# Spacing of the Pool engine's indirect DMAs in the scatter and result loops

A Trainium2 kernel in raw Bass, reviewed for correctness before it was run.

## The reference

~~~python
import numpy as np
import jax
import jax.numpy as jnp
def _softmax(x, axis=-1):
    return jax.nn.softmax(x, axis=axis)
def _gelu(x):
    return jax.nn.gelu(x, approximate=True)
def _silu(x):
    return jax.nn.silu(x)
def _sigmoid(x):
    return jax.nn.sigmoid(x)
def _layernorm(x, axis=-1, eps=1e-05):
    m = jnp.mean(x, axis=axis, keepdims=True)
    v = jnp.var(x, axis=axis, keepdims=True)
    return (x - m) / jnp.sqrt(v + eps)
def _scatter_add(tgt, idx, src, axis=0):
    return tgt.at[idx].add(src)
def _segment_sum(src, seg, n):
    return jax.ops.segment_sum(src, seg, n)
kernel_name = 'mk_seq_postln_d1_jaxref_r8_6c5482'
def setup_inputs(seed: int=0):
    np.random.seed(seed)
    _w = jnp.asarray
    def _L0_attn_setup():
        import jax, jax.numpy as jnp
        import numpy as np
        B, T, C, R = (8, 128, 128, 64)
        EPS = 1e-05
        key = jax.random.key(seed)
        ks = jax.random.split(key, 8)
        x = jax.random.normal(ks[0], (B, T, C), dtype=jnp.float32)
        W_attn = jax.random.normal(ks[1], (3 * C, C), dtype=jnp.float32) * 0.02
        W_proj = jax.random.normal(ks[2], (C, C), dtype=jnp.float32) * 0.02
        lora_attn_A = jax.random.normal(ks[3], (C, R), dtype=jnp.float32) * 0.02
        lora_attn_B = jax.random.normal(ks[4], (R, 3 * C), dtype=jnp.float32) * 0.02
        lora_proj_A = jax.random.normal(ks[5], (C, R), dtype=jnp.float32) * 0.02
        lora_proj_B = jax.random.normal(ks[6], (R, C), dtype=jnp.float32) * 0.02
        bn_gamma = jnp.ones((3 * C,), dtype=jnp.float32)
        bn_beta = jnp.zeros((3 * C,), dtype=jnp.float32)
        return {'x': x, 'W_attn': W_attn, 'W_proj': W_proj, 'lora_attn_A': lora_attn_A, 'lora_attn_B': lora_attn_B, 'lora_proj_A': lora_proj_A, 'lora_proj_B': lora_proj_B, 'bn_gamma': bn_gamma, 'bn_beta': bn_beta}
    _L0_attn_in = _L0_attn_setup()
    def _L0_ffn_setup():
        import jax, jax.numpy as jnp
        import numpy as np
        B, S, D, E, H, K = (4, 256, 128, 8, 512, 2)
        EPS = 1e-06
        def _ln(x, scale, bias):
            m = jnp.mean(x, axis=-1, keepdims=True)
            v = jnp.mean(jnp.square(x - m), axis=-1, keepdims=True)
            return (x - m) * jax.lax.rsqrt(v + EPS) * scale + bias
        key = jax.random.key(seed)
        ks = jax.random.split(key, 4)
        s1 = 1.0 / np.sqrt(D)
        s2 = 1.0 / np.sqrt(H)
        return {'x': jax.random.normal(ks[0], (B, S, D), jnp.float32), 'router_ln_scale': jnp.ones((D,), jnp.float32), 'router_ln_bias': jnp.zeros((D,), jnp.float32), 'router_w': jax.random.normal(ks[1], (E, D), jnp.float32) * s1, 'router_b': jnp.zeros((E,), jnp.float32), 'expert_ln_scale': jnp.ones((E, D), jnp.float32), 'expert_ln_bias': jnp.zeros((E, D), jnp.float32), 'w1': jax.random.normal(ks[2], (E, H, D), jnp.float32) * s1, 'b1': jnp.zeros((E, H), jnp.float32), 'w2': jax.random.normal(ks[3], (E, D, H), jnp.float32) * s2, 'b2': jnp.zeros((E, D), jnp.float32)}
    _L0_ffn_in = _L0_ffn_setup()
    _d = {'L0_attn_x': _L0_attn_in['x'], 'L0_attn_W_attn': _L0_attn_in['W_attn'], 'L0_attn_W_proj': _L0_attn_in['W_proj'], 'L0_attn_lora_attn_A': _L0_attn_in['lora_attn_A'], 'L0_attn_lora_attn_B': _L0_attn_in['lora_attn_B'], 'L0_attn_lora_proj_A': _L0_attn_in['lora_proj_A'], 'L0_attn_lora_proj_B': _L0_attn_in['lora_proj_B'], 'L0_attn_bn_gamma': _L0_attn_in['bn_gamma'], 'L0_attn_bn_beta': _L0_attn_in['bn_beta'], 'L0_ffn_router_ln_scale': _L0_ffn_in['router_ln_scale'], 'L0_ffn_router_ln_bias': _L0_ffn_in['router_ln_bias'], 'L0_ffn_router_w': _L0_ffn_in['router_w'], 'L0_ffn_router_b': _L0_ffn_in['router_b'], 'L0_ffn_expert_ln_scale': _L0_ffn_in['expert_ln_scale'], 'L0_ffn_expert_ln_bias': _L0_ffn_in['expert_ln_bias'], 'L0_ffn_w1': _L0_ffn_in['w1'], 'L0_ffn_b1': _L0_ffn_in['b1'], 'L0_ffn_w2': _L0_ffn_in['w2'], 'L0_ffn_b2': _L0_ffn_in['b2']}
    _x0 = _d['L0_attn_x']
    _d['L0_attn_x'] = jax.random.normal(jax.random.fold_in(jax.random.key(seed), 1), (32, 256, 128), dtype=_x0.dtype)
    del _x0
    return _d
def reference(L0_attn_x, L0_attn_W_attn, L0_attn_W_proj, L0_attn_lora_attn_A, L0_attn_lora_attn_B, L0_attn_lora_proj_A, L0_attn_lora_proj_B, L0_attn_bn_gamma, L0_attn_bn_beta, L0_ffn_router_ln_scale, L0_ffn_router_ln_bias, L0_ffn_router_w, L0_ffn_router_b, L0_ffn_expert_ln_scale, L0_ffn_expert_ln_bias, L0_ffn_w1, L0_ffn_b1, L0_ffn_w2, L0_ffn_b2):
    def _L0_attn_ref(x, W_attn, W_proj, lora_attn_A, lora_attn_B, lora_proj_A, lora_proj_B, bn_gamma, bn_beta):
        import jax, jax.numpy as jnp
        import numpy as np
        B, T, C, R = (8, 128, 128, 64)
        EPS = 1e-05
        Bb, Tt, Cc = x.shape
        Wm_attn = W_attn + (lora_attn_A @ lora_attn_B).reshape(W_attn.shape)
        xa = jnp.einsum('btc,dc->btd', x, Wm_attn)
        mean = xa.mean(axis=(0, 1))
        var = xa.var(axis=(0, 1))
        xa = (xa - mean) * jax.lax.rsqrt(var + EPS) * bn_gamma + bn_beta
        q, k, v = jnp.split(xa, 3, axis=-1)
        scale = 1.0 / jnp.sqrt(jnp.asarray(Cc, dtype=x.dtype))
        att = jnp.einsum('btc,bsc->bts', q, k) * scale
        causal = jnp.tril(jnp.ones((Tt, Tt), dtype=bool))
        att = jnp.where(causal[None, :, :], att, -jnp.inf)
        att = jax.nn.softmax(att, axis=-1)
        y = jnp.einsum('bts,bsc->btc', att, v)
        y = jnp.einsum('btc,dc->btd', y, W_proj)
        Wm_proj = W_proj + (lora_proj_A @ lora_proj_B).reshape(W_proj.shape)
        y = jnp.einsum('btc,dc->btd', y, Wm_proj)
        return y
    def _L0_ffn_ref(x, router_ln_scale, router_ln_bias, router_w, router_b, expert_ln_scale, expert_ln_bias, w1, b1, w2, b2):
        import jax, jax.numpy as jnp
        import numpy as np
        B, S, D, E, H, K = (4, 256, 128, 8, 512, 2)
        EPS = 1e-06
        def _ln(x, scale, bias):
            m = jnp.mean(x, axis=-1, keepdims=True)
            v = jnp.mean(jnp.square(x - m), axis=-1, keepdims=True)
            return (x - m) * jax.lax.rsqrt(v + EPS) * scale + bias
        orig_shape = x.shape
        xf = x.reshape(-1, D)
        T = xf.shape[0]
        logits = _ln(xf, router_ln_scale, router_ln_bias) @ router_w.T + router_b
        probs = jax.nn.softmax(logits, axis=-1)
        topw, topi = jax.lax.top_k(probs, K)
        topw = topw / jnp.sum(topw, axis=-1, keepdims=True)
        gates = jnp.zeros((T, E), xf.dtype).at[jnp.arange(T)[:, None], topi].set(topw)
        def expert(ls, lb, W1, B1, W2, B2):
            h = jax.nn.gelu(_ln(xf, ls, lb) @ W1.T + B1, approximate=False)
            return h @ W2.T + B2
        ys = jax.vmap(expert)(expert_ln_scale, expert_ln_bias, w1, b1, w2, b2)
        out = jnp.einsum('te,etd->td', gates, ys)
        return out.reshape(orig_shape)
    x = L0_attn_x
    x = _layernorm(x + _L0_attn_ref(x, L0_attn_W_attn, L0_attn_W_proj, L0_attn_lora_attn_A, L0_attn_lora_attn_B, L0_attn_lora_proj_A, L0_attn_lora_proj_B, L0_attn_bn_gamma, L0_attn_bn_beta), axis=-1)
    x = _layernorm(x + _L0_ffn_ref(x, L0_ffn_router_ln_scale, L0_ffn_router_ln_bias, L0_ffn_router_w, L0_ffn_router_b, L0_ffn_expert_ln_scale, L0_ffn_expert_ln_bias, L0_ffn_w1, L0_ffn_b1, L0_ffn_w2, L0_ffn_b2), axis=-1)
    return x
_drawn_inputs = setup_inputs
def setup_inputs(seed=0):
    import zlib
    import numpy as np
    out = dict(_drawn_inputs(seed))
    spreads = {'L0_attn_bn_gamma': (1.0, 0.6),
     'L0_attn_bn_beta': (0.0, 0.1),
     'L0_ffn_router_ln_scale': (1.0, 0.2),
     'L0_ffn_router_ln_bias': (0.0, 0.1),
     'L0_ffn_router_b': (0.0, 0.1),
     'L0_ffn_expert_ln_scale': (1.0, 0.2),
     'L0_ffn_expert_ln_bias': (0.0, 0.1),
     'L0_ffn_b1': (0.0, 0.1),
     'L0_ffn_b2': (0.0, 0.1)}
    factors = {'L0_attn_lora_attn_A': 3.675,
     'L0_attn_lora_attn_B': 2.988,
     'L0_attn_lora_proj_A': 4.241,
     'L0_attn_lora_proj_B': 4.139}
    for name, (base, spread) in spreads.items():
        noise = np.random.default_rng([zlib.crc32(name.encode()), seed]).standard_normal(out[name].shape)
        drawn = base * np.exp(spread * noise) if base else spread * noise
        out[name] = jnp.asarray(drawn.astype(out[name].dtype))
    for name, factor in factors.items():
        out[name] = (out[name] * factor).astype(out[name].dtype)
    return out
~~~

## The kernel before

This version passed the check below.

Parts that the change does not touch are left out, as marked.

~~~python
import math
from contextlib import ExitStack
import concourse.bass as bass
from concourse import mybir
F32 = mybir.dt.float32
BF16 = mybir.dt.bfloat16
F16 = mybir.dt.float16
I32 = mybir.dt.int32
U32 = mybir.dt.uint32
ALU = mybir.AluOpType
ACT = mybir.ActivationFunctionType
AXX = mybir.AxisListType.X
P = 128
MASKED = -1e30
EPS_BN = 1e-5
EPS_POST = 1e-5
EPS_FFN = 1e-6
class Progress:
    def __init__(self, eng, sem):
        self.eng, self.sem, self.base, self.n = eng, sem, 0, 0
    def did(self, ins):
        ins.then_inc(self.sem, 1)
        self.n += 1
    def settle(self, at=None):
        self.eng.wait_ge(self.sem, self.base + (self.n if at is None else at))
def wait(eng, sem, value):
    if isinstance(value, int) and value <= 0:
        return
    eng.wait_ge(sem, value)
def run_steps(eng, step, total, unroll, front, back, progress=None, per_loop=0):
# ... lines 31 to 33 left out
    if loops:
        start = progress.n if progress else 0
        with eng.Fori(0, loops) as i:
            if progress:
# ... lines 38 to 40 left out
            if progress:
                assert progress.n - start == per_loop, (progress.n - start, per_loop)
        if progress:
            progress.base, progress.n = 0, start + loops * per_loop
    for k in range(front + loops * unroll, total):
        step(k, k % unroll, k // unroll, k)
def build(nc, x, x_t, wide, low, r_b, w1_t, b1_rows, w2_t, b2, out):
    NB, T, C = x.shape
    _, E, H = w1_t.shape
    R = low.shape[0]
    HC = H // P
    NTOK = NB * T
    NT = NTOK // P
    TPB = T // P
    CAP = NTOK + P
    DUMMY = E * CAP
    NB0 = 18
    NTILE0 = 2 * NB0 * TPB - (E - 1)
    NTILE = 2 * NT + E - 1
    N_LEFT = 2 * (E - 1)
    PARTS = (E + 1, 2 * E + 1)
    NPART = PARTS[1]
    assert C == P and TPB == 2
    assert NTILE0 <= P and NTILE - NTILE0 <= P
    W = P + 4
    DATA, FIRST, TOK, MEAN, ROOT, ROOT0 = E, E + P, E + P + 1, E + P + 2, E + P + 3, E + P + 4
    XW = ROOT0 + 1
    VW = E + P
    queue = nc.dram_tensor("queue", [DUMMY + E * P, W], F32, kind="Internal").ap()
    N_PADS = 2 * E * P
    ybuf = nc.dram_tensor("ybuf", [2 * NTOK + N_PADS, P], F32, kind="Internal").ap()
    with ExitStack() as ctx:
        def sb(name, shape, dt=F32):
            return ctx.enter_context(nc.sbuf_tensor(name, shape, dt))
        def sem(name):
            return ctx.enter_context(nc.semaphore(name))
        bank = [ctx.enter_context(nc.psum_tensor(f"bank{i}", [P, 512], F32)) for i in range(8)]
# ... lines 78 to 84 left out
        def carver(region):
            used = [0]
            def carve(shape):
# ... lines 88 to 90 left out
                used[0] += n
                assert used[0] <= region.shape[1]
                names = "abcd"[:len(shape) - 1]
                return region[:, at:at + n].rearrange(f"p ({' '.join(names)}) -> p {' '.join(names)}",
# ... lines 95 to 110 left out
        N_SMALL, N_WARM = 3, 7
# ... lines 112 to 114 left out
        CH = 4
        NCH = NT // CH
        pad_rows = sb("pad_rows", [P, E, W])
        s_x = [sem(f"s_x{c}") for c in range(NCH)]
        XT_B = 4
# ... lines 120 to 138 left out
        cov = sb("cov", [P, P + 1])
        scr3 = sb("scr3", [P, 3, P])
        bn = sb("bn", [P, 5, 3])
        MSQ, SCALE, MEAN_Y, SQ, SHIFT = range(5)
# ... lines 143 to 150 left out
        MT = sb("MT", [P, P])
# ... lines 152 to 168 left out
        def fold_bank(e):
            return bank[(6, 4, 5)[e] if e < W1_FIRST else 6]
        s_w1 = [sem(f"s_w1_{n}") for n in range(-(-E // 3))]
        s_w2, s_wt, s_wc, s_dl, s_fl, s_b1s = [sem(n) for n in ("s_w2", "s_wt", "s_wc", "s_dl", "s_fl", "s_b1s")]
        U = 4
# ... lines 174 to 181 left out
        SCAT = 16 * 2 * TPB
# ... lines 183 to 188 left out
        pos_i = sb("pos_i", [P, NB, TPB, 2], I32)
        (s_z, s_v, s_zs, s_vs, s_sc, s_mx, s_p, s_pt, s_pts, s_y, s_oh, s_rk, s_pos, s_mv6, s_ln, s_rr, s_ge,
         s_yr) = [sem(n) for n in (
            "s_z", "s_v", "s_zs", "s_vs", "s_sc", "s_mx", "s_p", "s_pt", "s_pts", "s_y", "s_oh", "s_rk",
            "s_pos", "s_mv6", "s_ln", "s_rr", "s_ge", "s_yr")]
        s_scat = [sem("s_scat0"), sem("s_scat1")]
# ... lines 195 to 197 left out
        FULL, UP, ALL = range(3)
        tiles_i, tiles_s = sb("tiles_i", [P, 3, E], I32), sb("tiles_s", [P, 3, E], I32)
        tiles = sb("tiles", [P, 3, E])
        reach, used = sb("reach", [P, E + 1]), sb("used", [P, E])
        count = sb("count", [P, 2, E])
# ... lines 203 to 223 left out
        PROLOGUE, EARLY = 3, (1, 2)
        FOLD_AT = 6
        PE_STEP_AT_TILE = {0: NB + 2, 2: NB + 3}
        DVE_STEP_AT_TILE = {0: NB + 2, 2: NB + 3}
        COUNT0 = NB0 + 3
        LATE_GE = 2
        s_padd = sem("s_padd")
        XR, YR, IR = 4, 32, 64
# ... lines 232 to 234 left out
        hs = late([P, 2, HC, P])
        ysb = late([P, YR, P])
        yrow = sb("yrow", [P, IR], I32)
        s_xg = [sem(f"s_xg{i}") for i in range(XR)]
        s_yo = [sem(f"s_yo{i}") for i in range(YR)]
        s_ix, s_xn = sem("s_ix"), sem("s_xn")
        s_gt, s_gts, s_w1s, s_h, s_hs, s_yy, s_ys = [sem(n) for n in (
            "s_gt", "s_gts", "s_w1s", "s_h", "s_hs", "s_yy", "s_ys")]
        LAG = N_LEFT + 7
        FIN = 17
        assert LAG + 2 * FIN + 2 <= NTILE - NTILE0 and FIN <= NB0
        UF = 6
        in_w1r = carver(w1r[:].rearrange("p e h -> p (e h)"))
# ... lines 248 to 252 left out
        UNITS = [(FIN,)] + [(n, n + 1) for n in range(FIN + 1, NB, 2)]
        BANKS = (6, 7, 0, 1, 2, 3, 4, 5)
        N_LATE = NB - FIN
        assert len(UNITS) == len(BANKS) and [n for unit in UNITS for n in unit] == list(range(FIN, NB))
        POOL_UNITS = 5
        N_OWN = 13
        diag = sb("diag", [P, N_OWN, TPB, 2, P])
        diag_more = fold_l[:].rearrange("p (n t k) c -> p n t k c", t=TPB, k=2)
        def diag_of(n):
            return diag[:, n - FIN] if n < FIN + N_OWN else diag_more[:, n - FIN - N_OWN]
        DIAG_AT = 42
        yb_w1 = carver(w1T[:].rearrange("p e h -> p (e h)"))([P, 8, TPB, 2, P])
        def yb_late(n):
            if n == FIN:
                return yb_last[:, 0]
            m = n - FIN - 1
            return yb_w1[:, m] if m < 8 else yb_last[:, 1] if m == 8 else yb[:, m - 9]
        def acc(u):
            n_tiles = len(UNITS[u]) * TPB
# ... lines 272 to 295 left out
        def _(sp):
# ... lines 297 to 317 left out
            def load_rows(j, slot):
# ... lines 319 to 321 left out
                sp.dma_start(xg[:, slot], queue[bass.ds(row, P), :]).then_inc(s_xg[slot], 16)
            sp.wait_ge(s_scat[0], SCAT * NB0)
            sp.wait_ge(s_tab, 1)
            sp.wait_ge(s_sc, NB)
            EARLY_T = 33
# ... lines 327 to 329 left out
                    sp.wait_ge(s_pad, 1)
                    sp.wait_ge(s_pad2, 1)
                    pad(j - (EARLY_T - E))
            run_steps(sp, lambda n, q, use, known: load_rows(n + EARLY_T, (q + EARLY_T) % XR), NTILE0 - EARLY_T, XR, 0, 0)
            def load_y(n):
                wait(sp, s_comb, n - UF + 1)
                sp.dma_start(yb[:, n % UF].rearrange("p t k c -> p t (k c)"), y_v[n]).then_inc(s_yb[n % UF], 16)
            def load_unit(u):
                for n in UNITS[u]:
                    sp.dma_start(yb_late(n).rearrange("p t k c -> p t (k c)"), y_v[n]).then_inc(s_yl[u], 16)
            def store(n):
                sp.wait_ge(s_os, n + 1)
                sp.dma_start(out_v[n], x_all[:, n * TPB:(n + 1) * TPB, DATA:DATA + P]).then_inc(s_out, 16)
            def results_written(n_tiles):
                for j in range(n_tiles - YR, n_tiles):
                    sp.wait_ge(s_yo[j % YR], 16 * (j // YR + 1))
            sp.wait_ge(s_scat[1], SCAT * (NB - NB0))
            sp.wait_ge(s_padd, 16 * E)
            sp.wait_ge(s_tab, 2)
            STORE_LAG, stored = 6, 0
            for i in range(NTILE - NTILE0):
                j = NTILE0 + i
                load_rows(j, j % XR)
                n, second = divmod(i - LAG, 2)
                if i == LAG:
                    results_written(NTILE0 + N_LEFT)
                if i >= LAG and not second and n < FIN:
                    load_y(n)
                if second and 0 <= n - STORE_LAG < FIN - 2:
                    store(n - STORE_LAG)
                    stored = n - STORE_LAG + 1
            assert FIN + 1 == NB0
            load_unit(0)
            while stored < FIN - 2:
                store(stored)
                stored += 1
            sp.wait_ge(s_w1s, NTILE)
            sp.wait_ge(s_comb, FIN)
            results_written(NTILE)
            for u in range(1, len(UNITS)):
                load_unit(u)
            for n in range(stored, NB):
                store(n)
            sp.wait_ge(s_out, 16 * NB)
        @block.gpsimd
        def _(pool):
            pg = Progress(pool, s_pool)
            pool.memset(warm[:], 0.0).then_inc(s_warm, 1)
            pool.memset(x_all[:, :, FIRST:FIRST + 1], 1.0).then_inc(s_one, 1)
            pg.did(pool.memset(ones[:], 1.0))
            pg.did(pool.memset(ones_b[:], 1.0))
            pg.did(pool.memset(ones_h[:], 1.0))
            pg.did(pool.memset(cv3[:], 0.0))
            pg.did(pool.iota(base_h[:], [[0, TPB], [CAP // P, E]], base=0, channel_multiplier=0,
                             allow_small_or_imprecise_dtypes=True))
            pg.did(pool.memset(own[:], 0.0))
            pg.did(pool.memset(one_col[:], 1.0))
            pg.did(pool.memset(zero_col[:], 0.0))
            pg.did(pool.memset(mask_b[:], 0.0))
            pg.did(pool.iota(iota_e[:], [[1, E]], base=0, channel_multiplier=0, allow_small_or_imprecise_dtypes=True))
            pg.did(pool.iota(g_iota[:], [[1, NPART]], base=1, channel_multiplier=0,
                             allow_small_or_imprecise_dtypes=True))
            for g in range(2):
                pg.did(pool.iota(look[:, g, 1, 0:PARTS[g] - 1], [[0, g + 1], [1, E]], base=0, channel_multiplier=0,
                                 allow_small_or_imprecise_dtypes=True))
                pg.did(pool.memset(look[:, g, 1, PARTS[g] - 1:PARTS[g]], E - 1.0))
                pg.did(pool.memset(base[:, g, PARTS[g] - 1:PARTS[g]], float(DUMMY)))
                pg.did(pool.memset(start[:, g, 0:1], float(g * NTILE0)))
            pg.did(pool.memset(neg_half[:], -0.5))
            pg.did(pool.iota(x_all[:, :, TOK], [[2 * P, NT]], base=0, channel_multiplier=2,
                             allow_small_or_imprecise_dtypes=True))
            pg.did(pool.memset(e_col[:], math.e))
            pg.did(pool.memset(eps_0[:], EPS_POST))
            pg.did(pool.memset(eps_1[:], EPS_POST * EPS_FFN))
            pg.did(pool.iota(j_iota[:], [[NTILE0, 2]], base=0, channel_multiplier=1, allow_small_or_imprecise_dtypes=True))
            pg.did(pool.iota(part[:], [[0, 1]], base=0, channel_multiplier=1, allow_small_or_imprecise_dtypes=True))
            pg.did(pool.iota(base[:, 0, 0:E], [[CAP, E]], base=0, channel_multiplier=0,
                             allow_small_or_imprecise_dtypes=True))
            pg.settle()
            pg.did(pool.affine_select(out=ident[:], in_=ones[:], pattern=[[-1, P]], compare_op=ALU.is_equal,
                                      fill=0.0, base=0, channel_multiplier=1))
            pg.did(pool.affine_select(out=ident_b[:], in_=ones_b[:], pattern=[[-1, P]], compare_op=ALU.is_equal,
                                      fill=0.0, base=0, channel_multiplier=1))
            pg.did(pool.affine_select(out=mask_b[:], in_=mask_b[:], pattern=[[0, 2], [-1, P]], compare_op=ALU.is_ge,
                                      fill=MASKED, base=0, channel_multiplier=1))
            for n in range(3):
                pg.did(pool.affine_select(out=own[:], in_=own[:], pattern=[[-1, E]], compare_op=ALU.not_equal,
                                          fill=1.0 / C, base=-32 * n, channel_multiplier=1))
                pg.settle()
            pg.did(pool.affine_select(out=before[:], in_=ones_h[:], pattern=[[1, P]], compare_op=ALU.is_gt,
                                      fill=0.0, base=0, channel_multiplier=-1))
            pg.did(pool.affine_select(out=not_before[:], in_=ones_h[:], pattern=[[-1, P]], compare_op=ALU.is_ge,
                                      fill=0.0, base=0, channel_multiplier=1))
            pg.settle()
            pool.sem_inc(s_const, 1)
            pg.did(pool.memset(pad_rows[:, :, 0:P], 0.0))
            pg.did(pool.memset(pad_rows[:, :, P:P + 1], -1.0))
            pg.did(pool.iota(pad_rows[:, :, P + 1:P + 2], [[P, E], [0, 1]], base=2 * NTOK, channel_multiplier=1,
                             allow_small_or_imprecise_dtypes=True))
            pg.did(pool.memset(pad_rows[:, :, P + 2:W], 0.0))
            pg.settle()
            pool.sem_inc(s_rows, 1)
            pool.wait_ge(s_var, 1)
            pool.tensor_tensor(rstd[:], bn[:, MSQ, :], neg_half[:], ALU.pow).then_inc(s_rstd, 1)
            def second_pads():
                pool.wait_ge(s_zero, 16)
                pg.did(pool.iota(pad_rows[:, :, P + 1:P + 2], [[P, E], [0, 1]], base=2 * NTOK + E * P,
                                 channel_multiplier=1, allow_small_or_imprecise_dtypes=True))
                pg.settle()
                pool.sem_inc(s_pad2, 1)
            FIRST_SENT = 2 * TPB * NB0
            def after_steps(n):
                wait(pool, s_y, 2 + n * 4 // 11 if n < 28 else min(NB, 12 + (n - 28) * 4 // 9))
            def after_tiles(n, j):
                tiles = (n - FIRST_SENT) * 2 // 3 - 5
                if j < tiles:
                    assert tiles < j + YR - 1
                    wait(pool, s_yy, tiles)
            def scatter(b, n, j):
                pool.wait_ge(s_pos, b + 1)
                own_wait(pool, s_own_pool)
                for t in range(TPB):
                    for c in range(2):
                        if n + 2 * t + c < FIRST_SENT:
                            after_steps(n + 2 * t + c)
                        else:
                            after_tiles(n + 2 * t + c, j)
                        pool.indirect_dma_start(
                            out=queue, out_offset=bass.IndirectOffsetOnAxis(pos_i[:, b, t, c:c + 1], 0),
                            in_=x_all[:, b * TPB + t, DATA:DATA + W], in_offset=None).then_inc(s_scat[b >= NB0], 16)
            def result_step(j, q, n):
                after_tiles(n, j)
                wait(pool, s_ys, j + 1)
                wait(pool, s_ix, j + 1)
                own_wait(pool, s_own_pool)
                pool.indirect_dma_start(
                    out=ybuf, out_offset=bass.IndirectOffsetOnAxis(yrow[:, j % IR:j % IR + 1], 0),
                    in_=ysb[:, q, :], in_offset=None).then_inc(s_yo[q], 16)
            def root(n):
                pool.wait_ge(s_mv, n + 1)
                pool.tensor_tensor(r7[:, n % UF], ve[:, n % UF], neg_half[:, 0:TPB], ALU.pow).then_inc(s_pw, 1)
            IN_A_ROW, BETWEEN = 6, 3
            sent, j = 0, 0
            for b in range(NB):
                scatter(b, sent, j)
                sent += 2 * TPB
                if b == NB0:
                    second_pads()
                if b >= NB0 + IN_A_ROW:
                    for j in range(j, j + BETWEEN):
                        result_step(j, j % YR, sent)
                        sent += 1
                    j += 1
                if b == NB0 + IN_A_ROW:
                    last = slice((NB - LATE_GE) * TPB, NT)
                    pool.wait_ge(s_gd, 1)
                    pool.tensor_tensor(ge[:, last], e_col[:, 0:LATE_GE * TPB], gd[:, last], ALU.pow).then_inc(s_gel, 1)
            for j in range(j, NTILE0):
                result_step(j, j % YR, sent)
                sent += 1
            ROOT_LAG = LAG + 3
            rooted = 0
            for j in range(NTILE0, NTILE):
                result_step(j, j % YR, sent)
                sent += 1
                n, second = divmod(j - NTILE0 - ROOT_LAG, 2)
                if n >= 0 and not second and n < FIN - 1:
                    root(n)
                    rooted = n + 1
            for n in range(rooted, FIN):
                root(n)
            for u in range(POOL_UNITS):
                pool.wait_ge(s_mv, FIN + u + 1)
                here = of_unit(u)
                pool.tensor_tensor(r8[:, here], ve8[:, here], neg_half[:, 0:1].to_broadcast([P, here.stop - here.start]),
                                   ALU.pow).then_inc(s_pw, 1)
        s_fold_pe, s_fold_dve = sem("s_fold_pe"), sem("s_fold_dve")
        @block.tensor
        def _(pe):
            mm, tr = pe.matmul, pe.transpose
            gram = bank[7][:, 0:P + 1]
            pe.wait_ge(s_warm, 1)
            for n in range(N_WARM):
                mm(bank[6][:, 0:P], warm[:], warm[:], start=True, stop=True)
            def fold_round(r):
                wait(pe, s_fold_dve, r)
                if r == 0:
                    pe.wait_ge(s_small, 16 * N_SMALL)
                    for a in range(3):
                        mm(bank[4][:, a * P:(a + 1) * P], aB[:, a * P:(a + 1) * P], aAT, start=True, stop=True)
                    last = mm(bank[2][:, 0:P], pB, pAT, start=True, stop=True)
                else:
                    pe.wait_ge(s_const, 1)
                    mm(bank[2][:, P:2 * P], wp, wpmT[:], start=True, stop=True)
                    mm(bank[2][:, 2 * P:3 * P], wpmT[:], wp, start=True, stop=True)
                    mm(bank[2][:, 3 * P:3 * P + E], rls_bc[:], rwT, start=True, stop=True)
                    mm(bank[2][:, 3 * P + E:3 * P + 2 * E], rlb_bc[:], rwT, start=True, stop=False)
                    mm(bank[2][:, 3 * P + E:3 * P + 2 * E], ones[0:1, :], rb[:], start=False, stop=True)
                    for g in range(3):
                        last = tr(bank[5][:, g * P:(g + 1) * P], wmT[:, g * P:(g + 1) * P], ident[:])
                last.then_inc(s_fold_pe, 1)
            ROUND_AFTER_CHUNK = {4: 0, 9: 1}
            def fold_w1(e):
                pe.wait_ge(s_w1[e // 3], 16 * len(range(E)[e // 3 * 3:e // 3 * 3 + 3]))
                if e == 0:
                    pe.wait_ge(s_fl, 1)
                    pe.wait_ge(s_b1s, 1)
                wait(pe, s_wc, e if e > W1_FIRST else e - W1_FIRST + 1)
                mm(fold_bank(e)[:], fold_l[:, e, :], w1r[:, e], start=True, stop=False)
                mm(fold_bank(e)[:], pick_b[:, e, :], b1s[:], start=False, stop=True).then_inc(s_wt, 1)
            for c in range(NCH):
                pe.wait_ge(s_x[c], 16)
                if c == 0:
                    pe.wait_ge(s_one, 1)
                for t in range(CH):
                    r = c * CH + t
                    last = mm(gram, x_all[:, r, DATA:DATA + P], x_all[:, r, DATA:DATA + P + 1], start=(r == 0),
                              stop=(r == NT - 1))
                if c in ROUND_AFTER_CHUNK:
                    fold_round(ROUND_AFTER_CHUNK[c])
            last.then_inc(s_gram, 1)
            pe.wait_ge(s_cov, 1)
            for g in range(3):
                last = mm(bank[3][:, g * (P + 1):(g + 1) * (P + 1)], wmT[:, g * P:(g + 1) * P], cov[:], start=True,
                          stop=True)
            last.then_inc(s_proj, 1)
            mm(bank[2][:, 3 * P + 2 * E:3 * P + 3 * E], wp2[:], wvvT[:, 0:E], start=True, stop=True).then_inc(s_wr, 1)
            for e in range(W1_FIRST):
                fold_w1(e)
            pe.wait_ge(s_qk, 1)
            mm(bank[2][:, 0:P], wn[:, 0, :], wn[:, 1, :], start=True, stop=True)
            mm(bank[2][:, P:P + 1], wn[:, 1, :], t01[:], start=True, stop=True).then_inc(s_m, 1)
            pe.wait_ge(s_qk, 2)
            mm(bank[3][:, 0:VW], wn[:, 2, :], wp2T[:], start=True, stop=True)
            mm(bank[3][:, VW:2 * VW], tv_bc[:], wp2T[:], start=True, stop=True).then_inc(s_vw, 1)
            tally = bank[7][:, 0:TPB * E]
            def add(weights, first, last, columns):
                return mm(columns, weights[:], m_sum[:, first:last + 1, :].rearrange("p t e -> p (t e)"), start=False,
                          stop=False, skip_group_check=True)
            mm(tally, ones_h[:], base_h[:].rearrange("p t e -> p (t e)"), start=True, stop=False,
               skip_group_check=True)
            def count_batch(b):
                add(not_before, b * TPB, b * TPB + 1, tally)
                return add(ones_h, b * TPB + 1, b * TPB + 1, tally[:, 0:E])
            def make_z(b):
                if b % XT_B == 0:
                    pe.wait_ge(s_xt[b // XT_B], 16)
                wait(pe, s_zs, b)
                mm(bank[0][:, 0:T], MT[:], xT[:, b * T:(b + 1) * T], start=True, stop=True).then_inc(s_z, 1)
            def start_v(b):
                wait(pe, s_vs, b)
                mm(bank[1][:, 0:TPB * (E + VW)], ones_b[:], cv3[:], start=True, stop=False)
            def start_scores(b):
                wait(pe, s_p, b - 1)
                mm(bank[2 + b % 2][:, 0:2 * P], ident_b[:], mask_b[:], start=True, stop=False)
            def make_v(b):
                for t in range(TPB):
                    last = mm(bank[1][:, t * (E + VW):(t + 1) * (E + VW)], xT[:, b * T + t * P:b * T + (t + 1) * P],
                              wvvT[:], start=False, stop=(t == TPB - 1))
                last.then_inc(s_v, 1)
            def scores(b, s):
                pe.wait_ge(s_zs, b + 1)
                sc = bank[2 + s]
                x0, x1 = xT[:, b * T:b * T + P], xT[:, b * T + P:(b + 1) * T]
                mm(sc[:, 0:P], zT[:, s, 0:P], x0, start=False, stop=False)
                mm(sc[:, P:2 * P], zT[:, s, P:T], x1, start=False, stop=True)
                mm(sc[:, 2 * P:3 * P], zT[:, s, P:T], x0, start=True, stop=True).then_inc(s_sc, 1)
            def turn_p(b):
                s = b % 2
                pe.wait_ge(s_p, b + 1)
                wait(pe, s_pts, b)
                if b == 0:
                    pe.wait_ge(s_wc, W1_FIRST)
                for n in range(3):
                    last = tr(bank[4][:, n * P:(n + 1) * P], pr[:, s, n, :], ident[:])
                last.then_inc(s_pt, 1)
            def attend(b):
# ... lines 607 to 612 left out
                mm(bank[5][:, VW:2 * VW], prT[:, s, 2, :], v0, start=True, stop=False)
                mm(bank[5][:, VW:2 * VW], prT[:, s, 1, :], v1, start=False, stop=True).then_inc(s_y, 1)
            def rank(b):
                pe.wait_ge(s_oh, b + 1)
                wait(pe, s_pos, b)
                here = b * TPB
                if b:
                    add(not_before, here - TPB, here - 1, tally)
                    add(ones_h, here - 1, here, tally)
                else:
                    add(ones_h, here, here, tally[:, E:2 * E])
                add(before, here, here + 1, tally).then_inc(s_rk, 1)
# ... lines 625 to 692 left out
            def ffn_step(k, q, use, known):
# ... lines 694 to 708 left out
                if known is None or 0 <= known - 2 < NTILE:
# ... lines 710 to 714 left out
                    for h in range(HC):
                        last = mm(bank[4 + s][:, 0:P], hs[:, s, h, :],
                                  w2T[:, bass.ds(e, 1), h, :].rearrange("p a d -> p (a d)"),
                                  start=(h == 0), stop=(h == HC - 1))
                    last.then_inc(s_yy, 1)
                if known in PE_STEP_AT_TILE:
                    step = PE_STEP_AT_TILE[known]
# ... lines 722 to 751 left out
        def _(act):
# ... lines 753 to 776 left out
            def copy_v(b):
                act.wait_ge(s_v, b + 1)
                wait(act, s_y, b - U + 1)
                from_x = bank[1][:, 0:2 * (E + VW)].rearrange("p (t c) -> p t c", t=TPB)
                cp(x_all[:, of_batch(b), 0:E], from_x[:, :, 0:E])
# ... lines 782 to 791 left out
            def copy_p(b):
                act.wait_ge(s_pt, b + 1)
                wait(act, s_y, b - 1)
                cp(prT[:, b % 2].rearrange("p t c -> p (t c)"), bank[4][:, 0:3 * P]).then_inc(s_pts, 1)
            def exponentials(b):
# ... lines 797 to 840 left out
            AHEAD = 2
# ... lines 842 to 846 left out
            def ffn_step(k, q, use, known):
# ... lines 848 to 853 left out
                if known is None or 0 <= known - 1 < NTILE:
                    j, s = k - 1, (q - 1) % 2
                    act.wait_ge(s_h, j + 1)
                    wait(act, s_yy, j - 1)
                    act.activation(hs[:, s].rearrange("p h t -> p (h t)"), bank[2 + s][:], ACT.Gelu).then_inc(s_hs, 1)
            def norm(n):
# ... lines 860 to 880 left out
            NORM_LAG = LAG + 8
# ... lines 882 to 885 left out
            LOOP = 2 * XR
# ... lines 887 to 907 left out
        def _(v):
# ... lines 909 to 912 left out
            def fold_round(r):
                v.wait_ge(s_fold_pe, r + 1)
                if r == 0:
# ... lines 916 to 918 left out
                    op(v.tensor_tensor(wpmT[:], bank[2][:, 0:P], wpT, ALU.add))
                else:
                    op(v.tensor_copy(wp2T[:, E:VW], bank[2][:, P:2 * P]))
                    op(v.tensor_copy(wp2[:], bank[2][:, 2 * P:3 * P]))
# ... lines 923 to 957 left out
            for g in range(3):
                op(v.tensor_tensor_reduce(scr3[:, g, :], pj[:, g, 0:P], wn[:, g, :], 1.0, EPS_BN, ALU.mult, ALU.add,
                                          bn[:, MSQ, g:g + 1]))
            op(v.tensor_copy(bn[:, MEAN_Y, :], pj[:, :, P]))
# ... lines 962 to 1018 left out
            def residual(b):
                v.wait_ge(s_y, b + 1)
                pg.settle()
                for t in range(TPB):
# ... lines 1023 to 1071 left out
            def attend_step(k, q, use, known):
# ... lines 1073 to 1082 left out
                if has[2]:
                    v.wait_ge(s_y, b2 + 1)
                    pg.settle()
                    for t in range(TPB):
# ... lines 1087 to 1148 left out
            N_TILES = (NTILE0, NTILE - NTILE0)
            def spread_parts(g):
                n = PARTS[g] - 1
                tiles_of = tiles[:, FULL, :] if g == 0 else count[:].rearrange("p a e -> p (a e)")
                op(v.tensor_tensor_scan(out=start[:, g, 1:n + 1], data0=ones[:, 0:n], data1=tiles_of,
                                        initial=float(g * NTILE0), op0=ALU.mult, op1=ALU.add))
# ... lines 1155 to 1175 left out
            def list_first_group(n):
                if n == 0:
                    pg.settle()
                    with nc.allow_low_precision(reason="whole numbers up to 2 * NT"):
                        v.tensor_reduce(n0_h[:], oh_all[:, 0:NB0 * TPB].rearrange("p t k e -> p e (t k)"),
                                        AXX, ALU.add).then_inc(s_n0, 1)
                if n == 2:
# ... lines 1183 to 1192 left out
                if n == 5:
                    op(v.tensor_copy(tiles[:, FULL:ALL, :], tiles_s[:, FULL:ALL, :]))
                if n == 6:
                    spread_parts(0)
# ... lines 1197 to 1218 left out
            def list_second_group():
# ... lines 1220 to 1223 left out
                op(v.tensor_copy(ends_i[:], bank[7][0:1, 0:E]))
                op(v.tensor_scalar(reach[:], start[:, 0, 0:E + 1], float(NTILE0), None, ALU.min))
                pg.settle()
                v.sem_inc(s_pad, 1)
# ... lines 1228 to 1230 left out
                pg.settle()
                op(v.tensor_copy(tiles[:, ALL, :], tiles_s[:, ALL, :]))
                op(v.tensor_tensor(count[:, 0, :], tiles[:, UP, :], used[:], ALU.subtract))
                op(v.scalar_tensor_tensor(out=base[:, 1, 0:E], in0=used[:], scalar=float(P), in1=base[:, 0, 0:E],
                                          op0=ALU.mult, op1=ALU.add))
                op(v.scalar_tensor_tensor(out=base[:, 1, E:2 * E], in0=tiles[:, UP, :], scalar=float(P),
                                          in1=base[:, 0, 0:E], op0=ALU.mult, op1=ALU.add))
                pg.settle()
                op(v.tensor_tensor(count[:, 1, :], tiles[:, ALL, :], tiles[:, UP, :], ALU.subtract))
                for part in (spread_parts, compare_parts, count_parts, pick_part, take_part, sum_part, finish_table):
                    pg.settle()
# ... lines 1242 to 1247 left out
            LAST = 3
            def evict(j, q, use):
                e = v.value_load(tab_e[0:1, bass.ds(j, 1)], min_val=0, max_val=E - 1)
                v.wait_ge(s_yy, j + 1)
                wait(v, s_yo[q], use * 16)
                v.tensor_tensor(ysb[:, q, :], bank[4 + q % 2][:, 0:P],
                                b2_bc[:, bass.ds(e * P, P)], ALU.add).then_inc(s_ys, 1)
            def normalise(k, q, use):
                v.wait_ge(s_xg[q % XR], (use * (YR // XR) + q // XR) * 16 + 16)
                row = xg[:, q % XR, 0:P]
                v.tensor_scalar(row, row, xg[:, q % XR, MEAN - DATA:MEAN - DATA + 1],
                                xg[:, q % XR, ROOT - DATA:ROOT - DATA + 1], ALU.subtract, ALU.mult).then_inc(s_xn, 1)
                wait(v, s_yo[q], (use - IR // YR + 1) * 16)
                v.scalar_tensor_tensor(out=yrow[:, k % IR:k % IR + 1], in0=xg[:, q % XR, FIRST - DATA:FIRST - DATA + 1],
                                       scalar=tab_bc[:, bass.ds(k, 1)], in1=xg[:, q % XR, TOK - DATA:TOK - DATA + 1],
                                       op0=ALU.is_equal, op1=ALU.add).then_inc(s_ix, 1)
            def ffn_step(k, q, use, known):
                normalise(k + 1, (q + 1) % YR, use + (q + 1) // YR)
                if known is None or known >= LAST:
                    evict(k - LAST, (q - LAST) % YR, use if q >= LAST else use - 1)
            assert YR <= DIAG_AT - 2 and DIAG_AT + NB - FIN < NTILE0
            def gates_on_diagonals(n):
                for t in range(TPB):
# ... lines 1271 to 1274 left out
            v.wait_ge(s_go, 16)
            for k in range(YR):
                ffn_step(k, k % YR, 0, k)
                if k in DVE_STEP_AT_TILE:
                    step = DVE_STEP_AT_TILE[k]
# ... lines 1280 to 1284 left out
                if k == 14:
                    take_table(1)
            for k in range(YR, NTILE0):
                if k == DIAG_AT - 2:
                    v.wait_ge(s_ge, NB - LATE_GE)
# ... lines 1290 to 1302 left out
                if k == DIAG_AT + NB - FIN:
                    pg.settle()
                    v.sem_inc(s_diag, 1)
                ffn_step(k, k % YR, k // YR, k)
            def add_rows(n, k):
                for t in range(TPB):
# ... lines 1309 to 1327 left out
            def combine(n, second):
                pg.settle()
                if not second:
# ... lines 1331 to 1336 left out
                    if n > 2:
                        shift(n - 3)
                else:
                    if n < FIN:
                        for ins in add_rows(n, 1):
# ... lines 1342 to 1349 left out
            def unit_shift(u):
                here = of_unit(u)
                if u < POOL_UNITS:
                    v.wait_ge(s_pw, FIN + u + 1)
                else:
                    v.wait_ge(s_rr, NB + u - POOL_UNITS + 1)
                v.scalar_tensor_tensor(out=sh8[:, here], in0=mv8[:, here, 0], scalar=-1.0, in1=r8[:, here],
# ... lines 1357 to 1370 left out
            for i in range(NTILE - NTILE0):
                j = NTILE0 + i
                if j + 1 < NTILE:
                    normalise(j + 1, (j + 1) % YR, (j + 1) // YR)
                evict(j - LAST, (j - LAST) % YR, (j - LAST) // YR)
                n, second = divmod(i - LAG - 1, 2)
                if 0 <= n <= FIN:
                    combine(n, second)
            for j in range(NTILE - LAST, NTILE):
                evict(j, j % YR, j // YR)
            for n in (FIN - 2, FIN - 1):
                shift(n)
# ... lines 1383 to 1385 left out
NAMES = ("x", "W_attn", "W_proj", "lora_attn_A", "lora_attn_B", "lora_proj_A", "lora_proj_B", "bn_gamma", "bn_beta")
FFN_NAMES = ("router_ln_scale", "router_ln_bias", "router_w", "router_b", "expert_ln_scale", "expert_ln_bias",
             "w1", "b1", "w2", "b2")
def kernel(**inputs):
# ... lines 1390 to 1417 left out
    for name, a in laid.items():
        arrays[name] = np.ascontiguousarray(a)
        args.append(nc.dram_tensor(name, a.shape, mybir.dt.from_np(a.dtype), kind="ExternalInput").ap())
    shape = inputs["L0_attn_x"].shape
    out = nc.dram_tensor("out", shape, F32, kind="ExternalOutput").ap()
# ... lines 1423 to 1426 left out
~~~

## The change

The Pool engine issues all the indirect DMAs that scatter token rows into the expert queue and expert results into `ybuf`. The earlier version spread them out with formulas that waited on TensorE progress through `s_y` and `s_yy`. This version drops those formulas and follows every indirect DMA with a short fixed `memset` of the spent scratch tensor `scr3`. The spacing then no longer depends on another engine's counters, and the loops no longer carry a running count of DMAs sent.

~~~diff
--- before.py
+++ after.py
@@ -436,63 +436,50 @@
                 pg.did(pool.iota(pad_rows[:, :, P + 1:P + 2], [[P, E], [0, 1]], base=2 * NTOK + E * P,
                                  channel_multiplier=1, allow_small_or_imprecise_dtypes=True))
                 pg.settle()
                 pool.sem_inc(s_pad2, 1)
-            FIRST_SENT = 2 * TPB * NB0
-            def after_steps(n):
-                wait(pool, s_y, 2 + n * 4 // 11 if n < 28 else min(NB, 12 + (n - 28) * 4 // 9))
-            def after_tiles(n, j):
-                tiles = (n - FIRST_SENT) * 2 // 3 - 5
-                if j < tiles:
-                    assert tiles < j + YR - 1
-                    wait(pool, s_yy, tiles)
-            def scatter(b, n, j):
+            def pause():
+                pool.memset(scr3[:, 0:2, :], 0.0)
+            def scatter(b):
                 pool.wait_ge(s_pos, b + 1)
                 own_wait(pool, s_own_pool)
                 for t in range(TPB):
                     for c in range(2):
-                        if n + 2 * t + c < FIRST_SENT:
-                            after_steps(n + 2 * t + c)
-                        else:
-                            after_tiles(n + 2 * t + c, j)
                         pool.indirect_dma_start(
                             out=queue, out_offset=bass.IndirectOffsetOnAxis(pos_i[:, b, t, c:c + 1], 0),
                             in_=x_all[:, b * TPB + t, DATA:DATA + W], in_offset=None).then_inc(s_scat[b >= NB0], 16)
-            def result_step(j, q, n):
-                after_tiles(n, j)
+                        pause()
+            def result_step(j, q):
                 wait(pool, s_ys, j + 1)
                 wait(pool, s_ix, j + 1)
                 own_wait(pool, s_own_pool)
                 pool.indirect_dma_start(
                     out=ybuf, out_offset=bass.IndirectOffsetOnAxis(yrow[:, j % IR:j % IR + 1], 0),
                     in_=ysb[:, q, :], in_offset=None).then_inc(s_yo[q], 16)
+                pause()
             def root(n):
                 pool.wait_ge(s_mv, n + 1)
                 pool.tensor_tensor(r7[:, n % UF], ve[:, n % UF], neg_half[:, 0:TPB], ALU.pow).then_inc(s_pw, 1)
             IN_A_ROW, BETWEEN = 6, 3
-            sent, j = 0, 0
+            j = 0
             for b in range(NB):
-                scatter(b, sent, j)
-                sent += 2 * TPB
+                scatter(b)
                 if b == NB0:
                     second_pads()
                 if b >= NB0 + IN_A_ROW:
                     for j in range(j, j + BETWEEN):
-                        result_step(j, j % YR, sent)
-                        sent += 1
+                        result_step(j, j % YR)
                     j += 1
                 if b == NB0 + IN_A_ROW:
                     last = slice((NB - LATE_GE) * TPB, NT)
                     pool.wait_ge(s_gd, 1)
                     pool.tensor_tensor(ge[:, last], e_col[:, 0:LATE_GE * TPB], gd[:, last], ALU.pow).then_inc(s_gel, 1)
             for j in range(j, NTILE0):
-                result_step(j, j % YR, sent)
-                sent += 1
+                result_step(j, j % YR)
             ROOT_LAG = LAG + 3
             rooted = 0
             for j in range(NTILE0, NTILE):
-                result_step(j, j % YR, sent)
-                sent += 1
+                result_step(j, j % YR)
                 n, second = divmod(j - NTILE0 - ROOT_LAG, 2)
                 if n >= 0 and not second and n < FIN - 1:
                     root(n)
                     rooted = n + 1
~~~

## The check

The check is the build for the chip, then a run in the instruction-level simulator with its race detector on. The run must end, and the outputs must be finite and agree with the reference within bounds. The ways it can end:

A. it passes
B. a data race: two accesses to the same memory (SBUF, PSUM or DRAM) that nothing orders, a PSUM bank conflict among them
C. a semaphore race: a wait that different increments can meet, or an increment or clear that is not ordered with a wait and can change what the wait sees
D. deadlock or hang: instructions wait on each other for ever, whether the build finds the cycle, the simulator stops, or the run times out
E. NaN or inf turns up in an output or on the way
F. wrong values: finite, but they differ from the reference by more than the check allows
G. a read of memory that was never written or still holds another tile's data, or an access out of bounds
H. the build refuses the kernel: no space, an operand or instruction that the hardware rules do not allow, or a check of the builder such as low-precision accumulation
I. the chip stops the program with an error

## The review, before the run

Shapes: NB = 32, TPB = 2, NT = 64, E = 8, NB0 = 18. So NTILE0 = 72 - 7 = 65, NTILE = 135 and FIRST_SENT = 72.

**Ordering lost with the removed waits.** The question is whether `wait(pool, s_y, ...)` or `wait(pool, s_yy, tiles)` also ordered data.
- A scatter reads `pos_i[:, b, ...]` and `x_all[:, b * TPB + t, DATA:DATA + W]`. It keeps `pool.wait_ge(s_pos, b + 1)`, raised for batch b behind VectorE's own `v.wait_ge(s_y, b + 1)`.
- The old `s_y` wait reached at most 12 + 43*4//9 = 31, and only for n < 72. From b = 18 on it did not exist. There `after_tiles` began at tiles = -5 and did nothing for the first nine scatters, yet those scatters passed. The pacing was therefore not what protected `x_all`.
- A result DMA reads `ysb[:, q, :]` and `yrow`. It keeps `wait(pool, s_ys, j + 1)` and `wait(pool, s_ix, j + 1)`. `evict` waits `s_yy >= j + 1` before the write that raises `s_ys`, so TensorE progress through tile j still reaches Pool.
- Later Pool writes (`ge`, `r7`, `r8`) keep their waits on `s_gd` and `s_mv`.

**Counts.**
- `s_scat[0]` receives 18*4*16 = 1152, equal to `SCAT * NB0`. `s_scat[1]` receives 14*64, equal to its wait.
- Batches 24 to 31 issue three results each (0 to 23). The next loops issue 24 to 64 and 65 to 134. The `j += 1` after the inner loop still steps correctly, so all 135 results go out once and `s_yo[q]` gets its 16 per use.
- `s_y` and `s_yy` lose one waiter but no increments.

**Deadlock.** Waits are only removed. `pause()` waits for nothing, and the order of the remaining Pool work is unchanged.

**`scr3`, Pool against VectorE.** `pause()` writes `scr3[:, 0:2, :]`, the elementwise output of `v.tensor_tensor_reduce(scr3[:, g, :], ...)`. The same instruction writes `bn[:, MSQ, g:g + 1]`. Pool waits `s_var` and then reads `bn[:, MSQ, :]` for `rstd`, long before the first pause. The wait that makes this read legal also covers all three scratch writes, and `s_pos` comes later still. No other use of `scr3` appears in the shown code, and its values are never read there. It has its own `sb(...)` allocation and is not visibly carved into other buffers.

**`scr3`, Pool against Pool.** This place deserves the least trust. There are 128 + 135 = 263 memsets to the same bytes with no increment and no settle between them, apart from the one settle inside `second_pads()`. The kernel settles its same-engine read-after-write chains, for example the `own` loop. Here there is only write after write.
- The Trainium skill's GPSIMD reference gives core k the same 16 partitions in every instruction, and a core starts the next instruction after finishing its share. The hazard it describes is reading partitions another core wrote. Here each core overwrites its own bytes with the same zero.
- The seven warm-up matmuls into `bank[6][:, 0:P]` already write the same bytes without waits, and the previous version passed. That is TensorE, so it supports in-order overwrites without proving Pool is treated alike.
- A detector that demands a semaphore even for same-engine overwrites would report B at the second pause.

**DRAM.** Rows of `queue` and `ybuf` are chosen by the same tables, and loads are gated by the same `s_scat`, `s_padd` and `s_yo` totals. Issue order is unchanged.

**Pool queue load.** DMAs may go out earlier than before, but scatters remain limited by `s_pos` (four per batch) and results by `s_ys`. The old code left stretches unthrottled, and the pause adds a 256-element fp32 memset after each DMA. Overflow looks unlikely.

**Build and numerics.** `scr3[:, 0:2, :]` is a legal [128, 2, 128] fp32 SBUF write, and Pool touches no PSUM. No arithmetic changes. No leftover reference to `sent`, `FIRST_SENT` or the removed helpers remains in the shown code.

Chances: A 74%, B 16%, C 1%, D 3%, E 1%, F 2%, G 1%, H 1%, I 1%.

Forecast: A

## The result

The version failed with a data race.

~~~text
RaceCondition: Single-core race (core 0)
WRITE(scr3) without proper synchronization with prior op WRITE(scr3) which is Pool instruction #49, but this WRITE is only synchronized with Pool instructions through #47.
Prior Instruction I-2212 :  PL Memset out=[dt.float32@scr3_set:[[384, 128], [1, 256]]] mode=Const constant=0 
Current Instruction I-2216 :  PL Memset out=[dt.float32@scr3_set:[[384, 128], [1, 256]]] mode=Const constant=0 
~~~

## The repair

A later version passed the same check. Against the failing version:

~~~diff
--- before.py
+++ after.py
@@ -432,19 +432,20 @@
             pool.wait_ge(s_var, 1)
             pool.tensor_tensor(rstd[:], bn[:, MSQ, :], neg_half[:], ALU.pow).then_inc(s_rstd, 1)
             def second_pads():
                 pool.wait_ge(s_zero, 16)
                 pg.did(pool.iota(pad_rows[:, :, P + 1:P + 2], [[P, E], [0, 1]], base=2 * NTOK + E * P,
                                  channel_multiplier=1, allow_small_or_imprecise_dtypes=True))
                 pg.settle()
                 pool.sem_inc(s_pad2, 1)
             def pause():
-                pool.memset(scr3[:, 0:2, :], 0.0)
+                pg.settle()
+                pg.did(pool.memset(scr3[:, 0:2, :], 0.0))
             def scatter(b):
                 pool.wait_ge(s_pos, b + 1)
                 own_wait(pool, s_own_pool)
                 for t in range(TPB):
                     for c in range(2):
                         pool.indirect_dma_start(
                             out=queue, out_offset=bass.IndirectOffsetOnAxis(pos_i[:, b, t, c:c + 1], 0),
                             in_=x_all[:, b * TPB + t, DATA:DATA + W], in_offset=None).then_inc(s_scat[b >= NB0], 16)
                         pause()
~~~

## Why

The fault lies in the new helper and in where it is called. `pause()` is the single line `pool.memset(scr3[:, 0:2, :], 0.0)`. It follows every indirect DMA, four times in each `scatter(b)` and once in each `result_step`. Every call writes the same 256 fp32 elements per partition of `scr3`.

The memset carries no `then_inc` and is not passed to `pg.did`, so no semaphore counts its completion. Between two pauses of one `scatter(b)` no wait is printed at all, so nothing shown there orders the second write behind the first. The printed waits on Pool before a pause name other work. `s_ys` and `s_ix` carry VectorE results; the raise of `s_pos` and the body of `own_wait` are not printed. `pg.settle()` is not called between pauses, apart from the one inside `second_pads()`. That one runs once, so it cannot order the other pairs of pauses.

Events run as follows. One pause writes `scr3`. An indirect DMA is issued from the same engine. The next pause writes the same bytes. The detector looks for proof that the first write had finished and finds none. The tool's text says this: both operations are `PL Memset` with the same output pattern, `[[384, 128], [1, 256]]`. The prior one is "Pool instruction #49", and the current one is "only synchronized with Pool instructions through #47". Both writes are on one engine, so program order on Pool did not satisfy the detector.

VectorE is not a party. The earlier `tensor_tensor_reduce` writes to `scr3` do not appear in the message. The removed `s_y` and `s_yy` pacing is not in it either.

The repair changes two lines, both in `pause()`, and both are needed:
- `pg.did(pool.memset(scr3[:, 0:2, :], 0.0))` makes each memset raise Pool's progress semaphore and count in `pg.n`.
- `pg.settle()` in front of it waits until that semaphore has reached the count so far, which includes the preceding pause.

Each memset therefore starts only after the previous one has finished. That is a true ordering of the two writes, not a suppression of the check. Since it waits only on Pool work already issued, it adds no cross-engine cycle. The repair has no other lines. The removed pacing stays removed in the passing version, so deleting those waits did not cause the failure.

Three things are not settled. The numbers #47 and #49 cannot be mapped to loop trips, because the definition of `own_wait` is not printed and the tool's counting rule is not stated. Two successive pauses within one batch is the natural reading, but the message does not prove it. No run shows whether `scr3` split into alternating slots, or a settle placed less often, would pass (not run).

## On a chip

Probably only the checker objects: both instructions store the constant 0 to the same bytes, and no shown code reads `scr3` afterwards. The Trainium skill's GPSIMD reference says each Q7 core serves the same 16 partitions in every instruction and takes its next instruction after its own share, and the stale case it measures is a read of another core's partitions. No chip run is shown.

## The review in hindsight

The review found the exact place and the kind of event. It wrote that there are 263 memsets "to the same bytes with no increment and no settle between them", and that a strict detector "would report B at the second pause". It then gave B 16% and forecast A.

The step that went wrong is the weight put on "Here each core overwrites its own bytes with the same zero." That answers whether the chip would be harmed, but the check includes a race detector, which asks for a proven order. The support offered, the warm-up matmuls into `bank[6][:, 0:P]`, is TensorE evidence. The review said itself that this does not prove Pool is treated alike, yet the forecast leaned that way.

The code held a stronger sign. Every other Pool compute instruction printed either goes through `pg.did` or carries its own `then_inc`. The memset in `pause()` is the only one with neither. It also repeats on one address. Those two facts deserved more weight than the argument from equal values.

## What to carry to other kernels

When a change adds an instruction off TensorE that repeatedly writes one scratch buffer, check that a wait or an explicit drain makes each next write start only after the previous one has finished, even on the same engine and with the same value. The run above shows the race detector rejecting two identical Pool memsets for want of that order. Judge harm on the chip and acceptance by the checker separately, and do not carry what passes on TensorE over to Pool.
